# Start-up reordering: first normalisations, first field differences, warm-up matmuls and their waits

A Trainium2 kernel in raw Bass, reviewed for correctness before it was run.

## The reference

~~~python
import numpy as np
import jax
import jax.numpy as jnp
def _softmax(x, axis=-1):
    return jax.nn.softmax(x, axis=axis)
def _gelu(x):
    return jax.nn.gelu(x, approximate=True)
def _silu(x):
    return jax.nn.silu(x)
def _sigmoid(x):
    return jax.nn.sigmoid(x)
def _layernorm(x, axis=-1, eps=1e-5):
    m = jnp.mean(x, axis=axis, keepdims=True)
    v = jnp.var(x, axis=axis, keepdims=True)
    return (x - m) / jnp.sqrt(v + eps)
def _scatter_add(tgt, idx, src, axis=0):
    return tgt.at[idx].add(src)
def _segment_sum(src, seg, n):
    return jax.ops.segment_sum(src, seg, n)
kernel_name = 'mk_conv_preact_d1_conv_nchw256_efd0a5'
def setup_inputs(seed: int = 0):
    np.random.seed(seed)
    _w = jnp.asarray
    def _rec_inputs():
        import jax
        import jax.numpy as jnp
        _gk = jax.random.key(seed)
        x = -0.0003957 + 1 * jax.random.normal(jax.random.fold_in(_gk, 1), (16, 256, 56, 56), jnp.float32)
        return x
    x = _rec_inputs()
    def _L0_conv_setup():
        import jax, jax.numpy as jnp
        import numpy as np
        OFFSETS8 = ((0, 1), (0, -1), (1, 0), (-1, 0), (1, 1), (1, -1), (-1, 1), (-1, -1))
        DIRS = 8
        key = jax.random.key(seed)
        k1, k2, k3, k4 = jax.random.split(key, 4)
        B, C, H, W = (16, 256, 56, 56)
        x = jax.random.normal(k1, (B, C, H, W), dtype=jnp.float32)
        dw_weight = jax.random.normal(k2, (C, 1, 3, 3), dtype=jnp.float32) * 0.1
        pw_weight = jax.random.normal(k3, (DIRS * C, C), dtype=jnp.float32) * 0.05
        pw_bias = jax.random.normal(k4, (DIRS * C,), dtype=jnp.float32) * 0.01
        return {'x': x, 'dw_weight': dw_weight, 'pw_weight': pw_weight, 'pw_bias': pw_bias}
    _L0_conv_all = _L0_conv_setup()
    _L0_conv_in = {k: v for k, v in _L0_conv_all.items() if k in ('dw_weight', 'pw_weight', 'pw_bias', )}
    del _L0_conv_all
    return {
        "x": x,
        "L0_conv_dw_weight": _L0_conv_in["dw_weight"],
        "L0_conv_pw_weight": _L0_conv_in["pw_weight"],
        "L0_conv_pw_bias": _L0_conv_in["pw_bias"],
    }
def reference(x, L0_conv_dw_weight, L0_conv_pw_weight, L0_conv_pw_bias):
    import jax
    import jax.numpy as jnp
    def _L0_conv_ref(x, dw_weight, pw_weight, pw_bias):
        import jax, jax.numpy as jnp
        import numpy as np
        OFFSETS8 = ((0, 1), (0, -1), (1, 0), (-1, 0), (1, 1), (1, -1), (-1, 1), (-1, -1))
        DIRS = 8
        B, C, H, W = x.shape
        h = jax.lax.conv_general_dilated(x, dw_weight, window_strides=(1, 1), padding=((1, 1), (1, 1)), dimension_numbers=('NCHW', 'OIHW', 'NCHW'), feature_group_count=C)
        h = jax.nn.gelu(h, approximate=False)
        maps = jnp.einsum('bchw,oc->bohw', h, pw_weight) + pw_bias[None, :, None, None]
        maps = maps.reshape(B, DIRS, C, H, W)
        out = jnp.zeros_like(x)
        for i, (dx, dy) in enumerate(OFFSETS8):
            diff = jnp.roll(x, shift=(dy, dx), axis=(-2, -1)) - x
            out = out + maps[:, i] * diff
        return out
    def _gn(v, G=32, eps=1e-5):
        B_, C_, H_, W_ = v.shape
        g = v.reshape(B_, G, C_ // G, H_, W_)
        m = jnp.mean(g, axis=(2, 3, 4), keepdims=True)
        s = jnp.var(g, axis=(2, 3, 4), keepdims=True)
        return ((g - m) / jnp.sqrt(s + eps)).reshape(v.shape)
    def _ln_c(v, eps=1e-6):
        m = jnp.mean(v, axis=1, keepdims=True)
        s = jnp.var(v, axis=1, keepdims=True)
        return (v - m) / jnp.sqrt(s + eps)
    def _ln_t(v, eps=1e-5):
        m = jnp.mean(v, axis=-1, keepdims=True)
        s = jnp.var(v, axis=-1, keepdims=True)
        return (v - m) / jnp.sqrt(s + eps)
    def _to_tokens(v):
        B_, C_, H_, W_ = v.shape
        return v.reshape(B_, C_, H_ * W_).transpose(0, 2, 1)
    def _from_tokens(t, like):
        B_, C_, H_, W_ = like.shape
        return t.transpose(0, 2, 1).reshape(B_, C_, H_, W_)
    x = x + _L0_conv_ref(_gn(x), L0_conv_dw_weight, L0_conv_pw_weight, L0_conv_pw_bias)
    return x
_drawn_inputs = setup_inputs
def setup_inputs(seed=0):
    import zlib
    import numpy as np
    out = dict(_drawn_inputs(seed))
    spreads = {}
    factors = {}
    for name, (base, spread) in spreads.items():
        noise = np.random.default_rng([zlib.crc32(name.encode()), seed]).standard_normal(out[name].shape)
        drawn = base * np.exp(spread * noise) if base else spread * noise
        out[name] = jnp.asarray(drawn.astype(out[name].dtype))
    for name, factor in factors.items():
        out[name] = (out[name] * factor).astype(out[name].dtype)
    return out
~~~

## The kernel before

This version passed the check below.

Parts that the change does not touch are left out, as marked.

~~~python
import concourse.bass as bass
from concourse import mybir
from contextlib import ExitStack
import itertools
def preact_directional_conv(nc, x, pw_t, pw_b, dw, out):
    F32, F32R = mybir.dt.float32, mybir.dt.float32r
    ALU, ACT, AX = mybir.AluOpType, mybir.ActivationFunctionType, mybir.AxisListType
    P = 128
    B, C, H, W = x.shape
    HALVES = C // P
    DIRS = 8
    ROWS = 8
    TILES = H // ROWS
    PX = ROWS * W
    HP, WP = H + 2, W + 2
    TR = ROWS + 2
    PLANE = HP * WP
    GROUP = 8
    EPS = 1e-5
    STEPS = 2 * TILES
    BODIES = B // 2
    BANK = 512
    SLICES = 2
    SROWS = H // SLICES
    UP, DOWN, NEG = 0, 4, slice(1, 4)
    PAIRS = ((1, 5), (2, 6), (3, 7), (0, 4))
    GX_ROW = (1, 0, 2)
    NP = len(PAIRS)
    UNITS = HALVES * NP
    TAPS = 9
    CENTER = TAPS // 2
    TAPS_DVE = tuple(t for t in range(TAPS) if t != CENTER)
    NT = len(TAPS_DVE)
    CSTEPS = TILES
    SINGLE = CSTEPS - 1
    XROWS = 2 * TR
    H_SLOT = (0, 1, 2, 3, 0, 1, 2, 3, 1, 0, 2, 1, 3, 2)
    H_SLOTS = 4
    FIELD_AT = (0, 1, 2, 0, 1, 2, 0, 2, 0, 1, 2, 0, 1, 2)
    FIELD_FRESH = (0, 3, 6, 7, 8, 11)
    GXR, GXW = 3 * ROWS + 2, W + 1
    GYR, GYW = 3 * ROWS + 1, W
    assert len(FIELD_AT) == STEPS == len(H_SLOT)
    MAP_GROUPS = 3
    CONV_BANK = 2 * MAP_GROUPS
# ... lines 46 to 49 left out
    with ctx:
        def sb(name, shape, dt=F32):
            return ctx.enter_context(nc.sbuf_tensor(name, shape, dt))
        def sem(name):
            return ctx.enter_context(nc.semaphore(name))
# ... lines 55 to 62 left out
        PAIR_SUMS = HALVES * 2 * 2 * PX
# ... lines 64 to 72 left out
        GX_ALL = HALVES * GXR * GXW
# ... lines 74 to 101 left out
        psum = ctx.enter_context(nc.psum_tensor("psum", [P, 8, BANK], F32))
# ... lines 103 to 141 left out
        pb_sum = sem("pb_sum")
        w_sum = sem("w_sum")
        w_hi_s = sem("w_hi_s")
        w_lo_s = sem("w_lo_s")
# ... lines 146 to 155 left out
        field_s = sem("field_s")
        xn_s = sem("xn_s")
        start_s = sem("start_s")
        tap_s = sem("tap_s")
# ... lines 160 to 176 left out
        ADDS = NP - 1
        PROD0, ADD0 = UNITS, ADDS
        TPAIRS = TILES // 2
        LAST_UNITS = UNITS - HALVES
        HALF_STEPS = 2 * SLICES + 2
        MEASURES = HALVES * HALF_STEPS
        STAT = 11
        SCALES = 3
        CONSTS = 6
        PB_SUMS = 5
        CHUNKS = 4
        FIRST = HALVES * SLICES * CHUNKS + HALVES + 1
        XN_OF = tuple(2 * HALVES - 1 if s == SINGLE else 2 if s < 2 else 1 for s in range(CSTEPS))
        START_OF = tuple(HALVES if s == SINGLE else 1 for s in range(CSTEPS))
        TAPS_OF = tuple(HALVES * NT if s == SINGLE else NT for s in range(CSTEPS))
        def upto(table, b0, c):
            return b0 * sum(table) + ((c // CSTEPS) * sum(table) + sum(table[:c % CSTEPS]))
        GELU_AT, START_AT, HHI_AT, NORM_AT = 1, 1, 2, 7
        WRAP_AT = (4, 3)
        MEASURE_AT = ((-1, 4), (-1, 6), (-1, 6), (0, 3), (0, 5), (0, 5), (1, 3), (1, 5), (1, 5), (2, 3), (2, 5), (2, 5))
        MEASURE_SECOND = ((0, 3), (0, 4), (0, 5), (0, 6), (1, 3), (1, 4), (1, 5), (1, 6), (2, 2), (2, 3), (2, 4), (2, 5))
        STATS_TILE, SCALES_TILE = 3, 3
# ... lines 199 to 229 left out
                sp.wait_ge(final_s[g], 1)
                sp.dma_start(out_dst[B - 1, :, g, (TILES - 1) * PX:TILES * PX],
                             products[:, g, 0, :]).then_inc(last_sent[g], 16)
            for g in range(HALVES):
                sp.wait_ge(last_sent[g], 16)
            for i in range(2):
                sp.wait_ge(all_sent[i], 16 * (B * TPAIRS // 2))
            sp.wait_ge(all_sent[2], 16 * (B - 1))
        @block.gpsimd
        def _(pool):
            nc.gpsimd.memset(neg_half[:], -0.5).then_inc(consts, 1)
            nc.gpsimd.memset(zeros[:], 0.0).then_inc(consts, 1)
            nc.gpsimd.memset(moments[:], 0.0).then_inc(consts, 1)
            for i in range(2):
                nc.gpsimd.memset(xn[i][:], 0.0).then_inc(consts, 1)
            nc.gpsimd.memset(first_xn, 0.0).then_inc(consts, 1)
            pool.sem_inc(added_s, ADD0)
            pool.wait_ge(consts, CONSTS)
            for g in range(HALVES):
                for c in range(SLICES):
                    pool.wait_ge(first_in[g][c], 16)
                    nc.gpsimd.tensor_copy(rows_of(0, g, c), first[:, g, c]).then_inc(x_in[0][g], 16 // SLICES)
            pool.wait_ge(small_in, 32)
            nc.gpsimd.affine_select(diag, window(dw_f[:, 1, 0:1], [[1, TAPS], [0, P]]), pattern=[[0, TAPS], [1, P]],
                                    compare_op=ALU.is_equal, fill=0.0, base=0, channel_multiplier=-1).then_inc(diag_s, 1)
            def norm_scales(j, par):
                pool.wait_ge(stat, j * STAT + STAT)
                nc.gpsimd.tensor_tensor(rstd[par][:], var_eps[:], neg_half[:], ALU.pow).then_inc(scales, 1)
                pool.wait_ge(scales, j * SCALES + 1)
                nc.gpsimd.tensor_tensor(shift[par][:], mean_b[:, 0:3:2], rstd[par][:], ALU.mult).then_inc(scales, 1)
                if j == 0:
                    pool.wait_ge(pb_sum, PB_SUMS)
                nc.gpsimd.tensor_tensor(bias[par][:], pb_f[:], window(rstd[par][:], [[1, HALVES], [0, DIRS]]),
                                        ALU.mult).then_inc(scales, 1)
            def split_h(n, c):
                pool.wait_ge(hhi_s, n + (c + 1))
                slot = H_SLOT[c % STEPS]
                nc.gpsimd.tensor_tensor(hlo[:, slot], hid[:], hhi[:, slot].bitcast(F32),
                                        ALU.subtract).then_inc(hlo_s, 1)
            def differences(b0, nl, axis):
                t, ip = nl % TILES, (nl // TILES) % 2
                if t == 0 and axis == 0:
                    pool.wait_ge(wraps, b0 * 4 + (nl // TILES) * 4 + 4)
                lo = 0 if nl % STEPS in FIELD_FRESH else 1
                v, r, f = xpad[ip], t * ROWS, FIELD_AT[nl % STEPS] * ROWS
                if axis == 0:
                    nc.gpsimd.tensor_tensor(gx[:, :, f + 2 * lo:f + TR, :], v[:, :, r + 2 * lo:r + TR, 1:WP],
                                            v[:, :, r + 2 * lo:r + TR, 0:WP - 1],
                                            ALU.subtract).then_inc(field_s, 1)
                else:
                    nc.gpsimd.tensor_tensor(gy[:, :, f + lo:f + ROWS + 1, :], v[:, :, r + lo + 1:r + TR, 1:W + 1],
                                            v[:, :, r + lo:r + ROWS + 1, 1:W + 1],
                                            ALU.subtract).then_inc(field_s, 1)
            def add_pair(n0, nl, k):
                pool.wait_ge(prod_s, n0 * UNITS + (nl * UNITS + (k + 1) * HALVES + PROD0))
                if k > 1:
                    pool.wait_ge(added_s, n0 * ADDS + (nl * ADDS + k - 1 + ADD0))
                if k == 1:
                    a, p = sums_of(n0 + nl)[:, 1], products[:, 0]
                else:
                    a = sums_of(n0 + nl).rearrange("p g s x -> p (g s) x")
                    p = products[:, 2 * k - 3:2 * k - 1].rearrange("p g s x -> p (g s) x")
                nc.gpsimd.tensor_tensor(a, a, p, ALU.add).then_inc(added_s, 1)
            def send(n, sign, done):
                b, buf, used, t, width = place_of(n)
                pool.sem_inc(sends, 1)
                pool.dma_start(out_dst[b, :, :, t * PX:(t + width) * PX],
                               acc[buf][:, :, sign].rearrange("p g t x -> p g (t x)"),
                               accum_op=ALU.add).then_inc(done[buf], 16)
            def send_left(n):
                if n % TILES == 1:
                    pool.wait_ge(laid[n // TILES % 2], 16 * (n // TILES // 2 + 1))
                pool.wait_ge(added_s, (n + 1) * ADDS + ADD0)
                send(n, 0, left_sent)
            def send_right(n):
                b, buf, used, t, width = place_of(n)
                pool.wait_ge(left_sent[buf], 16 * (used + 1))
                send(n, 1, all_sent)
            def fold(n):
                pool.wait_ge(added_s, (n + 1) * ADDS + ADD0)
                a = sums_of(n)
                nc.gpsimd.tensor_tensor(a[:, :, 1], a[:, :, 1], a[:, :, 0], ALU.add).then_inc(fold_s, 1)
            def send_folded(n):
                pool.wait_ge(fold_s, n // TILES + 1)
                send(n, 1, all_sent)
            norm_scales(0, 0)
            for axis in range(2):
                differences(0, 0, axis)
            for kk in range(HALVES):
                pool.wait_ge(w_hi_s, kk + 1)
                nc.gpsimd.tensor_tensor(w_lo[:, kk], w_raw[:, kk], w_hi[:, kk].bitcast(F32),
                                        ALU.subtract).then_inc(w_lo_s, 1)
            def first_split(c, t, done):
                h = hid if c == 0 else first_hid
                if c == 0:
                    pool.wait_ge(hhi_s, 1)
                elif t == 0:
                    pool.wait_ge(first_hhi, 1)
                else:
                    pool.wait_ge(hhi_s, 2)
                slot = H_SLOT[c]
                nc.gpsimd.tensor_tensor(hlo[:, slot, t], h[:, t], hhi[:, slot, t].bitcast(F32),
                                        ALU.subtract).then_inc(done, 1)
            first_split(1, 0, first_lo)
            first_split(0, 0, first_lo)
            first_split(0, 1, hlo_s)
            first_split(1, 1, hlo_s)
            def body(n0, b0, last):
                for nl in range(STEPS):
                    t, par = nl % TILES, nl // TILES
                    more = lambda k: not (last and nl + k >= STEPS)
                    n = n0 + nl
                    if more(1):
                        differences(b0, nl + 1, 0)
                    if t == 0 and n:
                        send_folded(n - 1)
                    elif t and t % 2 == 0:
                        send_left(n - 1)
                    if more(1):
                        differences(b0, nl + 1, 1)
                    if more(2):
                        split_h(n0, nl + 2)
                    if more(1):
                        add_pair(n0, nl, 1)
                    if t == SCALES_TILE and not (last and par):
                        norm_scales(b0 + par + 1, 1 - par)
                    if more(1):
                        add_pair(n0, nl, 2)
                    if t and t % 2 == 0:
                        send_right(n - 1)
                    if more(1):
                        add_pair(n0, nl, 3)
                        if t == TILES - 1:
                            fold(n)
            def last_folds(n):
                a = sums_of(n)
                pool.wait_ge(prod_s, n * UNITS + LAST_UNITS + PROD0)
                nc.gpsimd.tensor_tensor(products[:, 1, 0, :], a[:, 1, 0], a[:, 1, 1], ALU.add).then_inc(right_folded, 1)
                pool.wait_ge(left_folded, 1)
                pool.wait_ge(prod_s, n * UNITS + LAST_UNITS + 1 + PROD0)
                nc.gpsimd.tensor_tensor(products[:, 0, 0, :], products[:, 0, 0, :], products[:, 2, 0, :],
                                        ALU.add).then_inc(left_added, 1)
                pool.wait_ge(left_added, 1)
                nc.gpsimd.tensor_tensor(products[:, 0, 0, :], products[:, 0, 0, :], products[:, 2, 1, :],
                                        ALU.add).then_inc(final_s[0], 1)
            run(body)
            last_folds(B * TILES - 1)
        @block.scalar
        def _(act):
            def wrap(b, par):
                for g in range(HALVES):
                    act.wait_ge(x_in[par][g], (b - par) * 8 + 16)
                v = xpad[par]
                nc.scalar.copy(v[:, :, 1:H + 1, 0:1], v[:, :, 1:H + 1, W:W + 1]).then_inc(wraps, 1)
                nc.scalar.copy(v[:, :, 1:H + 1, W + 1:WP], v[:, :, 1:H + 1, 1:2]).then_inc(wraps, 1)
                act.wait_ge(wraps, b * 4 + 2)
                nc.scalar.copy(v[:, :, 0:1, :], v[:, :, H:H + 1, :]).then_inc(wraps, 1)
                nc.scalar.copy(v[:, :, H + 1:HP, :], v[:, :, 1:2, :]).then_inc(wraps, 1)
            def slice_sum(rows, g, c):
                nc.scalar.activation(squares_out[:], rows, ACT.Copy,
                                     accum_out=part_sums[:, g, c:c + 1]).then_inc(measure, 1)
            def minus_mean(g):
                nc.scalar.activation(part_neg[:, g, :], part_sums[:, g, :], ACT.Copy, scale=-1.0 / (H * W),
                                     accum_out=moments[:, 2 * g:2 * g + 1]).then_inc(measure, 1)
            def slice_squares(rows, g, c):
                nc.scalar.activation(squares_out[:], rows, ACT.Square, bias=moments[:, 2 * g:2 * g + 1],
                                     accum_out=part_sq[:, g, c:c + 1]).then_inc(measure, 1)
            def variance(g):
                nc.scalar.activation(part_var[:, g, :], part_sq[:, g, :], ACT.Copy, scale=1.0 / (H * W),
                                     accum_out=moments[:, 2 * g + 1:2 * g + 2]).then_inc(measure, 1)
            def measure_step(b, par, i):
                g, j = divmod(i, HALF_STEPS)
                if j == 0:
                    act.wait_ge(x_in[par][g], (b - par) * 8 + 16)
                if i:
                    act.wait_ge(measure, b * MEASURES + i)
                else:
                    act.wait_ge(stat, b * STAT)
                if j < SLICES:
                    slice_sum(rows_of(par, g, j), g, j)
                elif j == SLICES:
                    minus_mean(g)
                elif j <= 2 * SLICES:
                    slice_squares(rows_of(par, g, j - SLICES - 1), g, j - SLICES - 1)
                else:
                    variance(g)
            def cast_weights(kk):
                nc.scalar.copy(w_hi[:, kk], w_raw[:, kk]).then_inc(w_hi_s, 1)
            def normalise(b0, c):
                ip, s, g, t = step_of(c)
                to, v = xn_of(c), xpad[ip]
                if s == 0:
                    act.wait_ge(scales, b0 * SCALES + ((c // CSTEPS) * SCALES + SCALES - 1))
                if s == SINGLE:
                    t = TILES - 1
                    halves = to[:].rearrange("p (g r) c -> p g r c", g=HALVES)
                    nc.scalar.copy(halves[:, :, TR - 1:TR, :], zeros[:, :, None, :]).then_inc(xn_s, 1)
                    for g in range(HALVES):
                        nc.scalar.activation(
                            halves[:, g, 0:TR - 1, 1:W + 1], v[:, g, t * ROWS:t * ROWS + TR - 1, 1:W + 1],
                            ACT.Identity, bias=shift[ip][:, g:g + 1], scale=rstd[ip][:, g:g + 1]).then_inc(xn_s, 1)
                    return
                r0 = 0 if t else 1
                if t == 0:
                    nc.scalar.copy(to[:, 0:1, :], zeros[:, 0:1, :]).then_inc(xn_s, 1)
                nc.scalar.activation(
                    to[:, r0:TR + ROWS, 1:W + 1], v[:, g, t * ROWS + r0:t * ROWS + TR + ROWS, 1:W + 1],
                    ACT.Identity, bias=shift[ip][:, g:g + 1], scale=rstd[ip][:, g:g + 1]).then_inc(xn_s, 1)
            def start_conv(n0, b0, c):
                ip, s, g, t = step_of(c)
                conv = conv_of(n0, c)
                act.wait_ge(xn_s, upto(XN_OF, b0, c + 1))
                if c > 2:
                    act.wait_ge(gelu_s, n0 + c)
                if s == SINGLE:
                    for g in range(HALVES):
                        nc.scalar.activation(conv[:, g, :].rearrange("p (r c) -> p r c", c=W),
                                             xn[c % 2][:, g * TR + 1:g * TR + 1 + ROWS, 1:1 + W], ACT.Copy,
                                             scale=dw_f[:, g, CENTER:CENTER + 1]).then_inc(start_s, 1)
                    return
                nc.scalar.activation(conv.rearrange("p a (r c) -> p a r c", c=W),
                                     xn_of(c)[:, 1:1 + 2 * ROWS, 1:1 + W].rearrange("p (a r) c -> p a r c", a=2),
                                     ACT.Copy, scale=dw_f[:, g, CENTER:CENTER + 1]).then_inc(start_s, 1)
            def gelu(n0, b0, c):
                act.wait_ge(tap_s, upto(TAPS_OF, b0, c + 1))
                if c:
                    act.wait_ge(hlo_s, n0 + c)
                nc.scalar.activation(hid[:], conv_of(n0, c), ACT.Gelu).then_inc(gelu_s, 1)
            def split_h_hi(n0, c):
                act.wait_ge(gelu_s, n0 + (c + 1))
                nc.scalar.copy(hhi[:, H_SLOT[c % STEPS]], hid[:]).then_inc(hhi_s, 1)
            def add_bias(n0, nl, u):
                ip, q = (nl // TILES) % 2, nl * UNITS + u
                if u == 0 and nl % TILES == 0:
                    act.wait_ge(scales, (n0 + nl) // TILES * SCALES + SCALES)
                for side in range(2):
                    d, g = unit_map(u, side)
                    act.wait_ge(maps_s, n0 * (2 * UNITS) + (2 * q + side + 1))
                    m = maps(n0 * UNITS + q)[:, side, :]
                    nc.scalar.activation(m, m, ACT.Identity, bias=bias[ip][:, g, d:d + 1],
                                         scale=rstd[ip][:, g:g + 1]).then_inc(biased_s, 1)
            def measure_at(n, u):
                b, t = divmod(n, TILES)
                if t == TILES - 1:
                    b, t = b + 1, -1
                if b + 1 < B:
                    places = MEASURE_AT if b else MEASURE_SECOND
                    for i in range(MEASURES):
                        if places[i] == (t, u):
                            measure_step(b + 1, (b + 1) % 2, i)
            act.wait_ge(consts, CONSTS)
            act.sem_inc(measure, MEASURES)
            wrap(0, 0)
            act.wait_ge(small_in, 32)
            def first_gelu_of(t, done):
                act.wait_ge(first_conv, t + 1)
                nc.scalar.activation(first_hid[:, t], conv_of(0, 1)[:, t, :], ACT.Gelu).then_inc(done, 1)
            normalise(0, 0)
            normalise(0, 1)
            start_conv(0, 0, 0)
            act.wait_ge(start_s, 1)
            act.sem_inc(start_s, 1)
            act.wait_ge(w_sum, PB_SUMS)
            for kk in range(HALVES):
                cast_weights(kk)
            normalise(0, 2)
            start_conv(0, 0, 2)
            first_gelu_of(0, first_gelu)
            act.wait_ge(first_gelu, 1)
            nc.scalar.copy(hhi[:, H_SLOT[1], 0], first_hid[:, 0]).then_inc(first_hhi, 1)
            gelu(0, 0, 0)
            split_h_hi(0, 0)
            first_gelu_of(1, gelu_s)
            act.wait_ge(gelu_s, 2)
            nc.scalar.copy(hhi[:, H_SLOT[1], 1], first_hid[:, 1]).then_inc(hhi_s, 1)
            normalise(0, 3)
            def body(n0, b0, last):
                for nl in range(STEPS):
                    t, par = nl % TILES, nl // TILES
                    more = lambda k: not (last and nl + k >= STEPS)
                    for u in range(UNITS):
                        add_bias(n0, nl, u)
                        measure_at(n0 + nl, u)
                        if u == GELU_AT and more(2):
                            gelu(n0, b0, nl + 2)
                        if u == START_AT and more(3):
                            start_conv(n0, b0, nl + 3)
                        if u == HHI_AT and more(2):
                            split_h_hi(n0, nl + 2)
                        if u == NORM_AT and more(4):
                            normalise(b0, nl + 4)
                        if (t, u) == WRAP_AT and not (last and par):
                            wrap(b0 + par + 1, 1 - par)
            run(body)
        @block.vector
        def _(dve):
            def group_stats(b):
                done = [0]
                def then(ins):
                    ins.then_inc(stat, 1)
                    done[0] += 1
                def wait():
                    dve.wait_ge(stat, b * STAT + done[0])
                by8 = lambda v: v.rearrange("p (a e) -> p a e", e=GROUP)
                wide = lambda v: window(v, [[1, 32 // GROUP], [0, GROUP]])
                dve.wait_ge(measure, b * MEASURES + MEASURES)
                then(nc.vector.transpose(mom_t[:], moments[:]))
                yield
                wait()
                then(nc.vector.reduce_sum(sums[:], by8(mom_t[:]), axis=AX.X))
                yield
                wait()
                then(nc.vector.tensor_scalar(by8(mean_t), wide(sums[:]), 1.0 / GROUP, None, ALU.mult))
                yield
                wait()
                then(nc.vector.tensor_tensor(dev_t, mom_t[:], mean_t, ALU.subtract))
                then(nc.vector.tensor_tensor(dev_s[:], mom_t[:], mean_t, ALU.subtract))
                yield
                wait()
                then(nc.vector.tensor_tensor(dev_t, dev_t, dev_s[:], ALU.mult))
                yield
                wait()
                then(nc.vector.reduce_sum(sums[:], by8(dev_t), axis=AX.X))
                yield
                wait()
                then(nc.vector.tensor_scalar(by8(devs_t), wide(sums[:]), 1.0 / GROUP, None, ALU.mult))
                yield
                wait()
                then(nc.vector.transpose(mean_b[:], mean_t))
                then(nc.vector.transpose(devs_b, devs_t))
                yield
                wait()
                then(nc.vector.scalar_tensor_tensor(var_eps[:], mean_b[:, 1:4:2], EPS, devs_b[:, 0:3:2],
                                                    ALU.add, ALU.add))
                yield
            def product(n0, nl, u, to):
                t, q = nl % TILES, nl * UNITS + u
                k, g = divmod(u, HALVES)
                r = FIELD_AT[nl] * ROWS
                if u == 0:
                    dve.wait_ge(field_s, n0 * 2 + (2 * nl + 2))
                if k < len(GX_ROW):
                    at = (g * GXR + r + GX_ROW[k]) * GXW
                    field = window(fields[:, at:at + 1], [[1, 2], [GXW, ROWS], [1, W]])
                else:
# ... lines 575 to 640 left out
            def half_tap(n0, b0, c, j, g):
                conv, ky, kx = conv_of(n0, c), *divmod(TAPS_DVE[j], 3)
                if j == 0:
                    dve.wait_ge(start_s, upto(START_OF, b0, c) + (g + 1))
                else:
                    dve.wait_ge(tap_s, upto(TAPS_OF, b0, c) + (2 * (j - 1) + g + 1))
                d = conv[:, g, :].rearrange("p (r c) -> p r c", c=W)
                nc.vector.scalar_tensor_tensor(
                    d, xn[c % 2][:, g * TR + ky:g * TR + ky + ROWS, kx:kx + W],
                    dw_f[:, g, TAPS_DVE[j]:TAPS_DVE[j] + 1], d, ALU.mult, ALU.add).then_inc(tap_s, 1)
            def tap(n0, b0, c, j):
# ... lines 652 to 654 left out
                if j == 0:
                    dve.wait_ge(start_s, upto(START_OF, b0, c + 1))
                else:
                    dve.wait_ge(tap_s, upto(TAPS_OF, b0, c) + j)
                d = conv.rearrange("p a (r c) -> p a r c", c=W)
                nc.vector.scalar_tensor_tensor(
# ... lines 661 to 680 left out
                                               ALU.subtract).then_inc(done, 1)
                nc.vector.tensor_tensor(part(DOWN), part(DOWN), part(3), ALU.add).then_inc(done, 1)
                dve.wait_ge(done, 1)
                nc.vector.tensor_tensor(part(UP), part(UP), part(6), ALU.subtract).then_inc(done, 1)
                dve.wait_ge(done, 2)
                nc.vector.tensor_tensor(part(DOWN), part(DOWN), part(7), ALU.add).then_inc(done, 1)
                rest = v[:, :, NEG.start * n:NEG.stop * n]
                nc.vector.tensor_scalar(rest, rest, -1.0, None, ALU.mult).then_inc(done, 1)
            measure_first()
            dve.wait_ge(first_s, FIRST)
            for _step in group_stats(0):
                pass
            dve.wait_ge(small_in, 32)
            join(pb_f, 1, pb_sum)
            dve.wait_ge(weights_in, 16)
            join(w_raw, C, w_sum)
            dve.sem_inc(prod_s, PROD0)
            for j in range(NT):
                tap(0, 0, 0, j)
            dve.wait_ge(tap_s, NT)
            dve.sem_inc(tap_s, NT)
            for j in range(NT):
                tap(0, 0, 2, j)
            dve.wait_ge(hlo_s, 2)
            stats = iter(())
            def stats_next():
                for _step in itertools.islice(stats, 1):
                    pass
            def body(n0, b0, last):
                nonlocal stats
                for nl in range(STEPS):
                    t, par = nl % TILES, nl // TILES
                    single = (nl + 3) % CSTEPS == SINGLE
                    taps = iter(range(NT) if not single and not (last and nl + 3 >= STEPS) else ())
                    half_taps = iter(itertools.product(range(NT), range(HALVES)) if single else ())
                    def half_tap_next():
                        for j, g in itertools.islice(half_taps, 1):
                            half_tap(n0, b0, nl + 3, j, g)
                    def tap_next():
                        for j in itertools.islice(taps, 1):
                            tap(n0, b0, nl + 3, j)
                        half_tap_next()
                        half_tap_next()
                    if last and nl == STEPS - 1:
                        last_tile(n0, nl)
                        return
                    first_product(n0, nl, 0)
                    first_product(n0, nl, 1)
                    assert single == (t == STATS_TILE)
                    if t == STATS_TILE and not (last and par):
                        stats = iter(group_stats(b0 + par + 1))
                    if single:
                        stats_next()
                        half_tap_next()
                        stats_next()
                        half_tap_next()
                        stats_next()
                        half_tap_next()
                        second_product(n0, nl)
                        stats_next()
                        second_add(n0, nl)
                        half_tap_next()
                    else:
                        tap_next()
                        second_product(n0, nl)
                        second_add(n0, nl)
                        tap_next()
                    stats_next()
                    kept_product(n0, nl, 3)
                    stats_next()
                    tap_next()
                    stats_next()
                    kept_product(n0, nl, 4)
                    stats_next()
                    tap_next()
                    stats_next()
                    kept_product(n0, nl, 5)
                    tap_next()
                    kept_product(n0, nl, 6)
                    tap_next()
                    tap_next()
                    kept_product(n0, nl, 7)
                    tap_next()
            run(body)
        @block.tensor
        def _(pe):
            WARM = 4
            HALVED_FIRST = (0, 2, 0, 2)
            HALVED = (4, 3, 0, 2)
            def make_maps(n0, nl, u):
                t, q = nl % TILES, nl * UNITS + u
                need = nl + (1 if t == TILES - 1 else 2)
                wanted = t % 2 == 0
                pe.wait_ge(prod_s, n0 * UNITS + (q - MAP_GROUPS + 1 + PROD0))
                first = n0 + nl == 0
                if first and u == 0:
                    pe.wait_ge(hhi_s, 1)
                    pe.wait_ge(first_hhi, 1)
                elif first and u == 1:
                    pe.wait_ge(hhi_s, need)
                elif n0 + nl == 1 and u == 0:
                    pe.wait_ge(hlo_s, 2)
                elif u == 0 and wanted:
                    pe.wait_ge(hhi_s, n0 + need)
                for side in range(2):
                    d, g = unit_map(u, side)
                    col = d * C + g * P
                    steps = [(w, hhi, kk) for kk in range(HALVES) for w in (w_hi, w_lo)]
                    steps += [(w_hi, hlo, kk) for kk in range(HALVES)]
                    for s, (w, h, kk) in enumerate(steps):
                        if u == 0 and side == 0 and s == 2 * HALVES and wanted:
                            if first:
                                pe.wait_ge(first_lo, 2)
                            else:
                                pe.wait_ge(hlo_s, n0 + need)
                        cuts = (0, PX)
                        if (t, u, side, s) == HALVED or (n0 + nl, u, side, s) == HALVED_FIRST:
                            cuts = (0, PX // 2, PX)
                        for x0, x1 in itertools.pairwise(cuts):
                            last = nc.tensor.matmul(maps(n0 * UNITS + q)[:, side, x0:x1], w[:, kk, col:col + P],
                                                    h_part(h, t, nl, kk)[:, x0:x1],
                                                    start=s == 0, stop=s == len(steps) - 1)
                    last.then_inc(maps_s, 1)
            def first_steps():
                pe.wait_ge(diag_s, 1)
                pe.wait_ge(x_in[0][1], 16)
                for _warm in range(WARM):
                    nc.tensor.matmul(psum[:, 0, 0:PX], diag[:, 0, :], xpad[0][:, 1, 1:1 + ROWS, 1:1 + W],
                                     start=True, stop=True)
                pe.wait_ge(xn_s, upto(XN_OF, 0, 2))
                for t in range(2):
                    for j in range(TAPS):
                        ky, kx = divmod(j, 3)
                        r = t * ROWS + ky
                        last = nc.tensor.matmul(conv_of(0, 1)[:, t, :], diag[:, j, :],
                                                xn[1][:, r:r + ROWS, kx:kx + W], start=j == 0, stop=j == TAPS - 1)
                    last.then_inc(first_conv, 1)
            first_steps()
            pe.wait_ge(w_lo_s, HALVES)
            def body(n0, b0, last):
                for nl in range(STEPS):
                    for u in range(UNITS):
                        make_maps(n0, nl, u)
            run(body)
def kernel(x, L0_conv_dw_weight, L0_conv_pw_weight, L0_conv_pw_bias):
    import numpy as np
    import concourse.bacc as bacc
    from concourse.bass_utils import run_bass_kernel_spmd
    x = np.ascontiguousarray(x)
    order = [0, 2, 4, 5, 1, 3, 6, 7]
    c = x.shape[1]
    pw = np.asarray(L0_conv_pw_weight).reshape(8, c, c)[order].reshape(8 * c, c)
    pb = np.asarray(L0_conv_pw_bias).reshape(8, -1, 128)[order]
    arrays = {
        "x": x,
        "pw_t": np.ascontiguousarray(pw.T),
        "pw_b": np.ascontiguousarray(pb.transpose(2, 1, 0)),
        "dw": np.ascontiguousarray(L0_conv_dw_weight).reshape(x.shape[1], 9),
    }
    nc = bacc.Bacc("TRN2", target_bir_lowering=False, num_devices=1)
    args = {k: nc.dram_tensor(k, a.shape, mybir.dt.from_np(a.dtype), kind="ExternalInput").ap()
            for k, a in arrays.items()}
    out = nc.dram_tensor("out", x.shape, mybir.dt.float32, kind="ExternalOutput").ap()
    preact_directional_conv(nc, out=out, **args)
    r = run_bass_kernel_spmd(nc, [arrays], core_ids=[0])
    return r.results[0]["out"]
~~~

## The change

The change shortens the start of the kernel. Step 1 is normalised before step 0, so TensorE can begin its nine-tap convolution of step 1 as soon as `xn[1]` is ready, with one fewer warm-up matmul and the smaller wait `XN_OF[1]`. On GpSimd the first x-difference is held until the weight joins on VectorE are done. The first y-difference moves behind the first `hlo` splits, so that the work on the critical path goes first.

~~~diff
--- before.py
+++ after.py
@@ -312,10 +312,10 @@
             def send_folded(n):
                 pool.wait_ge(fold_s, n // TILES + 1)
                 send(n, 1, all_sent)
             norm_scales(0, 0)
-            for axis in range(2):
-                differences(0, 0, axis)
+            pool.wait_ge(w_sum, PB_SUMS)
+            differences(0, 0, 0)
             for kk in range(HALVES):
                 pool.wait_ge(w_hi_s, kk + 1)
                 nc.gpsimd.tensor_tensor(w_lo[:, kk], w_raw[:, kk], w_hi[:, kk].bitcast(F32),
                                         ALU.subtract).then_inc(w_lo_s, 1)
@@ -333,8 +333,9 @@
             first_split(1, 0, first_lo)
             first_split(0, 0, first_lo)
             first_split(0, 1, hlo_s)
             first_split(1, 1, hlo_s)
+            differences(0, 0, 1)
             def body(n0, b0, last):
                 for nl in range(STEPS):
                     t, par = nl % TILES, nl // TILES
                     more = lambda k: not (last and nl + k >= STEPS)
@@ -483,10 +484,11 @@
             act.wait_ge(small_in, 32)
             def first_gelu_of(t, done):
                 act.wait_ge(first_conv, t + 1)
                 nc.scalar.activation(first_hid[:, t], conv_of(0, 1)[:, t, :], ACT.Gelu).then_inc(done, 1)
+            normalise(0, 1)
             normalise(0, 0)
-            normalise(0, 1)
+            act.wait_ge(xn_s, upto(XN_OF, 0, 2))
             start_conv(0, 0, 0)
             act.wait_ge(start_s, 1)
             act.sem_inc(start_s, 1)
             act.wait_ge(w_sum, PB_SUMS)
@@ -763,9 +765,9 @@
                     tap_next()
             run(body)
         @block.tensor
         def _(pe):
-            WARM = 4
+            WARM = 3
             HALVED_FIRST = (0, 2, 0, 2)
             HALVED = (4, 3, 0, 2)
             def make_maps(n0, nl, u):
                 t, q = nl % TILES, nl * UNITS + u
@@ -806,9 +808,9 @@
                 pe.wait_ge(x_in[0][1], 16)
                 for _warm in range(WARM):
                     nc.tensor.matmul(psum[:, 0, 0:PX], diag[:, 0, :], xpad[0][:, 1, 1:1 + ROWS, 1:1 + W],
                                      start=True, stop=True)
-                pe.wait_ge(xn_s, upto(XN_OF, 0, 2))
+                pe.wait_ge(xn_s, XN_OF[1])
                 for t in range(2):
                     for j in range(TAPS):
                         ky, kx = divmod(j, 3)
                         r = t * ROWS + ky
~~~

## The check

The check is the build for the chip, then a run in the instruction-level simulator with its race detector on. The run must end, and the outputs must be finite and agree with the reference within bounds. The ways it can end:

A. it passes
B. a data race: two accesses to the same memory (SBUF, PSUM or DRAM) that nothing orders, a PSUM bank conflict among them
C. a semaphore race: a wait that different increments can meet, or an increment or clear that is not ordered with a wait and can change what the wait sees
D. deadlock or hang: instructions wait on each other for ever, whether the build finds the cycle, the simulator stops, or the run times out
E. NaN or inf turns up in an output or on the way
F. wrong values: finite, but they differ from the reference by more than the check allows
G. a read of memory that was never written or still holds another tile's data, or an access out of bounds
H. the build refuses the kernel: no space, an operand or instruction that the hardware rules do not allow, or a check of the builder such as low-precision accumulation
I. the chip stops the program with an error

## The review, before the run

**Scales of the first image (least trusted).** `rstd[0]` and `shift[0]` are written once for image 0, by GpSimd in `norm_scales(0, 0)`, with `.then_inc(scales, 1)` each. ScalarE reads them in `normalise` as `bias=shift[ip][:, g:g + 1], scale=rstd[ip][:, g:g + 1]`.

The only wait ordering the two sits inside `normalise`: `if s == 0: act.wait_ge(scales, ...)`. For c = 0 it asks for `SCALES - 1` = 2, that is, rstd and shift. The code was written for c = 0 to go first, with c = 1 to 6 relying on ScalarE's program order.

`step_of` is not shown. `XN_OF` is indexed by `s in range(CSTEPS)` with CSTEPS = 7 and SINGLE = 6, so s should be `c % CSTEPS`. Then c = 1 has s = 1, g = 1, t = 0, which agrees with `diag` being built from `dw_f[:, 1, ...]`.

The new order is `normalise(0, 1)`, then `normalise(0, 0)`. The first call skips the branch. Before it, ScalarE has waited only on `consts`, `x_in[0][g]`, `wraps` and `small_in`. None of these follows GpSimd's `pow` or `mult`. The wait comes one call too late, so the activation writing `xn[1]` reads both scale tensors unordered with their writers.

The Trainium skill, "Trainium Architecture — The Big Picture", says engines run in parallel and synchronise only through semaphores, so nothing implicit helps.

**Which access comes first.** After the last slice of x arrives, ScalarE needs one GpSimd copy of 1568 elements (about 1.4 us), four short wrap copies (about 1 us) and the zero copy. VectorE must finish `measure_first`, then ten dependent stages of `group_stats`, and only then can GpSimd compute rstd. ScalarE probably reads about 1 to 2 us early, from memory never written. NaN would then enter `xn[1]`, and the later GpSimd write makes the conflicting pair. The symptom may therefore be a race report, NaN or an uninitialised read.

**`xn_s` counts, safe.** XN_OF is (2, 2, 1, 1, 1, 1, 4). The zero copy and activation of step 1 now bring the count to 2, and step 0 brings it to 4. TensorE's `pe.wait_ge(xn_s, XN_OF[1])` is 2 and correctly covers `xn[1]`. `start_conv(0, 0, 0)` asks for only 2 itself, which step 1 would satisfy. The added `act.wait_ge(xn_s, upto(XN_OF, 0, 2))` asks for 4 and closes that. Totals from c = 2 on are unchanged.

**`start_s` and `tap_s`, safe.** VectorE's taps of c = 0 wait for `start_s` 1, which follows the wait for 4. The manual increments for c = 1 are unchanged.

**`w_sum` on GpSimd, no cycle seen.** VectorE's five increments need `group_stats(0)`, `small_in`, the `pb_f` join and `weights_in`. `norm_scales(0, 0)` already waits for `pb_sum`. No shown step in that chain needs `field_s` or `w_lo_s`.

**`field_s`, safe.** `differences(0, 0, 0)` still waits for four `wraps`. `differences(0, 0, 1)` follows it on the same engine. The count is 2 before the body, and `product` at nl = 0 waits for 2, so the later `gy` write is covered. The splits placed before it need ScalarE, VectorE taps and TensorE's first convolution, none of which needs `field_s`.

**Aliases of `gy`, not fully visible.** Any buffer overwriting the first `gy` slot between the old and new positions would already have corrupted the version before. Moving the write later adds no visible hazard.

**Warm-up, safe.** Three warm matmuls instead of four still start and stop alone. Their result in `psum[:, 0]` is not accumulated onto.

**Shapes, dtypes and build rules.** No operand, shape or dtype changes. Numerics would match if the scales were ready.

Chances: A 5%, B 46%, C 2%, D 3%, E 23%, F 2%, G 18%, H 0.5%, I 0.5%.

Forecast: B

## The result

The version read memory that it had not written, or went out of bounds.

~~~text
RuntimeError: Attempt to read data for sbuf tensor shift0 (id: 37) accessed memory that's uninitialized
~~~

## The repair

A later version passed the same check. Against the failing version:

~~~diff
--- before.py
+++ after.py
@@ -479,18 +479,19 @@
                         if places[i] == (t, u):
                             measure_step(b + 1, (b + 1) % 2, i)
             act.wait_ge(consts, CONSTS)
             act.sem_inc(measure, MEASURES)
             wrap(0, 0)
             act.wait_ge(small_in, 32)
             def first_gelu_of(t, done):
                 act.wait_ge(first_conv, t + 1)
                 nc.scalar.activation(first_hid[:, t], conv_of(0, 1)[:, t, :], ACT.Gelu).then_inc(done, 1)
+            act.wait_ge(scales, SCALES - 1)
             normalise(0, 1)
             normalise(0, 0)
             act.wait_ge(xn_s, upto(XN_OF, 0, 2))
             start_conv(0, 0, 0)
             act.wait_ge(start_s, 1)
             act.sem_inc(start_s, 1)
             act.wait_ge(w_sum, PB_SUMS)
             for kk in range(HALVES):
                 cast_weights(kk)
~~~

## Why

**The fault.** The change swaps two calls on ScalarE, so that `normalise(0, 1)` runs before `normalise(0, 0)`. Both read the scales of image 0, through `bias=shift[ip][:, g:g + 1], scale=rstd[ip][:, g:g + 1]`.

The wait for those scales sits inside `normalise`, under a condition:

`if s == 0:`
`act.wait_ge(scales, b0 * SCALES + ((c // CSTEPS) * SCALES + SCALES - 1))`

For c = 0 and b0 = 0 the value is 0 + 0 + 3 − 1 = 2. For c = 1 the branch is skipped, taking s as `c % CSTEPS`; `step_of` is in the part left out. In the version that passed, c = 0 came first. Its wait also covered c = 1, because both run on ScalarE in program order. After the swap the first reader is the call with no wait.

**How the message arises.**

1. GpSimd writes `rstd[0]` and then `shift[0]` in `norm_scales(0, 0)`, each with `.then_inc(scales, 1)`. The function first waits for `stat` to reach `j * STAT + STAT`, which is 11.
2. Those 11 increments come from `group_stats(0)` on VectorE. It starts only after `measure_first()` and `dve.wait_ge(first_s, FIRST)`.
3. Before `normalise(0, 1)` ScalarE has waited only for `consts`, for `x_in[0][g]` and `wraps` inside `wrap(0, 0)`, and for `small_in`. The six instructions counted in `consts` fill `neg_half`, `zeros`, `moments`, the two `xn` buffers and `first_xn`. None fills a scale tensor.
4. ScalarE copies the zero row for t = 0 and then issues the activation of step 1. This is image 0, so no earlier image has left values in `shift[0]`.

The read came before the write, and the simulator stopped on it: "Attempt to read data for sbuf tensor shift0 (id: 37) accessed memory that's uninitialized". The same pair of accesses is also unordered, but the run ended at the read.

**The repair.** One line is added before the two calls: `act.wait_ge(scales, SCALES - 1)`. It waits for 2. The first increment comes from rstd. GpSimd then waits for `j * SCALES + 1` before it computes shift, which gives the second. At 2 both `rstd[0]` and `shift[0]` are in place.

This cures the fault. It puts back the missing edge from producer to consumer, and leaves nothing for the checker to object to in this pair. The wait inside `normalise(0, 0)` asks for the same 2 and is now already met. Step 1 is still normalised before step 0, so the new order is kept.

**Lines with no part in it.** The repaired version passed with every other edit of the change in place:

- the GpSimd wait on `w_sum`;
- the moved `differences(0, 0, 1)`;
- `WARM = 3`;
- TensorE's wait on `XN_OF[1]`;
- ScalarE's wait on `upto(XN_OF, 0, 2)`, which guards `start_conv(0, 0, 0)` against the new order of the `xn_s` increments.

**Not settled.** The message names only `shift0`. It does not show whether `rstd[0]` had been written by then. How early ScalarE arrived is not shown either.

## On a chip

Yes: ScalarE would scale and shift step 1 of image 0 with whatever bytes lay in those tensors if it arrived before GpSimd, and TensorE would build its first convolution from the wrong `xn[1]`. This rests on the code, in which ScalarE waits for no GpSimd write of the scales before `normalise(0, 1)`, and on the Trainium skill ("Trainium Architecture — The Big Picture"), which says the engines run in parallel and synchronise only through semaphores; it was not run on a chip.

## The review in hindsight

The review named the cause but chose another letter. It found that "The wait comes one call too late", and named both tensors, the writer and the skipped branch.

The choice of B over G went wrong at "NaN would then enter `xn[1]`, and the later GpSimd write makes the conflicting pair". That assumes the unwritten read goes through and the run continues to the second access. The review had already placed the read about 1 to 2 us before the write and called it "from memory never written". With that order, and with image 0 as the first writer of `shift[0]`, the read itself is the first event a checker can object to. The race needs an access that had not happened yet. G was given 18% against 46% for B.

There are two small slips. The review counts "ten dependent stages of `group_stats`", but the code yields nine times, with 11 increments. It also gives the last entry of XN_OF as 4, but `2 * HALVES - 1` with HALVES = 2 is 3, which matches the one zero copy and two activations of the SINGLE step. Neither affects the argument.

The parts marked safe agree with the repaired run, which kept all of them and passed.

## What to carry to other kernels

When calls to a helper are reordered, check for waits that the helper issues only for one index. Later calls on the same engine may be living on that wait, and the call moved to the front may then have none. For the first use of a buffer, list every write to it that a wait or program order places before that point. If the list is empty and the timing puts the read first, then for an SBUF tensor read as `shift[0]` is here, expect this simulator to report most such cases as an uninitialised read before any race.
